# A change to a kernel

A Trainium2 kernel in raw Bass. Each change is traced through the code before it is run; then its result is given, and at the end why.

## The inputs

The reference program's inputs, by name, type and shape:

~~~text
x: float32 [50000, 128]
src: int32 [25000]
dst: int32 [25000]
edge_attr_128: float32 [25000, 128]
L0_gnn_u: float32 [64, 128]
L0_gnn_W0: float32 [128, 384]
L0_gnn_b0: float32 [128]
L0_gnn_W1: float32 [128, 128]
L0_gnn_b1: float32 [128]
L0_gnn_W2: float32 [128, 128]
L0_gnn_b2: float32 [128]
L0_gnn_g0: float32 [128]
L0_gnn_bt0: float32 [128]
L0_gnn_g1: float32 [128]
L0_gnn_bt1: float32 [128]
L0_gnn_g2: float32 [128]
L0_gnn_bt2: float32 [128]
~~~

## The kernel

This version passes the check below. Parts that the changes do not touch are left out, as marked.

~~~python
import math
import concourse.bass as bass
from concourse import mybir
from contextlib import ExitStack
def gnn_resnorm_kernel(nc, x, src, edge_attr, u, W0, b0, W1, b1, W2, b2, g0, bt0, g1, bt1, g2, bt2, table, out):
    fp32, bf16, fp16, i32 = mybir.dt.float32, mybir.dt.bfloat16, mybir.dt.float16, mybir.dt.int32
    ALU = mybir.AluOpType
    ACT = mybir.ActivationFunctionType
    AX = mybir.AxisListType.X
    N, D = x.shape
    E = edge_attr.shape[0]
    P = 128
# ... lines 13 to 16 left out
    NB = NBF + 1
    NT = NB * BI
    HT = 4
    HC = HT * P
    NH = 2 * NB
# ... lines 22 to 27 left out
    RW = D + 1
# ... lines 29 to 38 left out
    PER = 4
    RING = 4
    FAR = 4.0e7
    RG = NT // HT
    RS = 42
# ... lines 44 to 46 left out
    PIECE = [LEVEL[b] // 4 - 2 for b in range(EB)]
    MORE = 10
    XH = NBF + MORE
    NX = NH - XH
    order, xs, pj = [], 0, 0
    for j in range(NH):
        if (2 * xs * (NH - 1) + NX - 1) // (2 * (NX - 1)) == j:
            order.append((2 * xs if xs < NBF - MORE else NHF + xs - (NBF - MORE), xs, None))
            xs += 1
        else:
            k = pj * MORE // XH
            more = (pj + 1) * MORE // XH > k
# ... lines 59 to 68 stand in the diff
    assert N % BI == 0 and NHF % BANKS == 0 and 0 < PL < P and 0 < EPL < P and HT * P == 512
    assert NE - EBF * BI == HT and EBF % RING == 0 and 2 * EBF == NBF and sorted(o[0] for o in order) == list(range(NH)) and NBF % BANKS == 0 and FAR > E * NT + SLOTS
    assert all((b - a) * NT % (ZP * ZT) == 0 for a, b in zip(ZB, ZB[1:]))
    x_full = x[0:NBF * BN, :].rearrange("(g p s i) f -> p s g (i f)", p=P, s=2, i=HT)
    x_last = x[NBF * BN:N, :].rearrange("(p s i) f -> p s (i f)", s=2, i=HT)
    o_full = out[0:NBF * BN, :].rearrange("(g p s i) f -> p s g (i f)", p=P, s=2, i=HT)
    o_last = out[NBF * BN:N, :].rearrange("(p s i) f -> p s (i f)", s=2, i=HT)
    e_full = edge_attr[0:ETF * P, :].rearrange("(p t) f -> p (t f)", p=P)
    e_last = edge_attr[ETF * P:E, :]
    src_full = src[0:ETF * P].rearrange("(p t) -> p t", p=P)
    src_last = src[ETF * P:E].rearrange("(p t) -> p t", t=1)
    tab = table[0:SLOTS, :].rearrange("(p j) c -> p (j c)", p=P)
    ctx = ExitStack()
    with ctx:
        def sb(name, shape, dt=fp32, where=ctx):
            return where.enter_context(nc.sbuf_tensor(name, shape, dt))
        def sem(name):
            return ctx.enter_context(nc.semaphore(name))
        ident = sb("ident", [P, P])
        lo1_row = sb("lo1_row", [P, P])
        W0aT = sb("W0aT", [P, P])
        vecs = sb("vecs", [P, 10])
        pick = sb("pick", [3 * RS, RS], bf16)
        rr2 = sb("rr2", [P, HC], bf16)
        stats = sb("stats", [P, NH, 6])
# ... lines 94 to 101 left out
        xr = sb("xr", [P, 4, HC])
        tabr = sb("tabr", [P, PER, HT * RW])
        stage = sb("stage", [P, 2, HC])
        oneh = sb("oneh", [P, 2, HC])
        h_last = tabr[:, 2:4, :].rearrange("p a c -> p (a c)")[:, 0:BI * PL]
        W1T, W2T = oneh[:, 0, 0:P], oneh[:, 0, P:2 * P]
        W1S, W2S = oneh[:, 0, 2 * P:3 * P], oneh[:, 0, 3 * P:4 * P]
        lnst = oneh[:, 1, 0:4 * HT * 6].rearrange("p (a i c) -> p a i c", a=2, i=2 * HT)
        lnm = oneh[:, 1, P:P + 4 * 5 * 2 * HT].rearrange("p (a k i) -> p a k i", a=4, k=5)
        ps = ctx.enter_context(nc.psum_tensor("ps", [P, 8, 512], fp32))
        sa = ExitStack()
        with sa:
            rows = sb("rows", [P, RING, BI, RW], where=sa)
            er = sb("er", [P, 4, BI * D], where=sa)
# ... lines 116 to 123 left out
            before = sb("before", [P, P], bf16, sa)
# ... lines 125 to 134 left out
            dump_i = sb("dump_i", [P, NE], i32, sa)
            dump = sb("dump", [P, NE], fp32, sa)
            posf = sb("posf", [P, BI], fp32, sa)
            most = sb("most", [P, EB * BI], fp32, sa)
            late = sb("late", [P, NE], fp32, sa)
            anylate = sb("anylate", [P, 1], bf16, sa)
            posI = sb("posI", [P, NE], i32, sa)
            zero = sb("zero", [ZP, ZT * RW], fp32, sa)
            wraw = sb("wraw", [P, 3, P], fp32, sa)
            vraw = sb("vraw", [10, P], fp32, sa)
            W0bT = sb("W0bT", [P, P], fp32, sa)
            W0cT = sb("W0cT", [P, P], fp32, sa)
            rcnt = sb("rcnt", [P, NT], fp32, sa)
            rsplit = sb("rsplit", [RG, 3, HC], bf16, sa)
            rleft = sb("rleft", [RG, HC], fp32, sa)
            xT_b = sb("xT_b", [P, HC], fp32, sa)
            tmax = sb("tmax", [P, 1], fp32, sa)
            f_e = sb("f_e", [P, D], fp32, sa)
            f_eT = sb("f_eT", [P, P], fp32, sa)
            f_p = sb("f_p", [P, D], fp32, sa)
            f_key = sb("f_key", [P, 4], fp32, sa)
            f_get = sb("f_get", [P, 1], i32, sa)
            f_put = sb("f_put", [P, 1], i32, sa)
            f_kb = sb("f_kb", [P, P], fp32, sa)
            f_same = sb("f_same", [P, P], fp32, sa)
            f_earlier = sb("f_earlier", [P, P], fp32, sa)
            f_junk = sb("f_junk", [P, P], fp32, sa)
# ... lines 162 to 173 stand in the diff
        zero_done = [sem(f"zero_done{c}") for c in range(len(ZB) - 1)]
        scat_done = [sem(f"scat_done{i}") for i in range(RING)]
# ... lines 176 to 181 stand in the diff
        x_in = [sem(f"x_in{i}") for i in range(4)]
        x2_in = [sem(f"x2_in{i}") for i in range(BANKS)]
        tab_in = [sem(f"tab_in{i}") for i in range(PER + 3)]
        w12_in, w12T_done, w12_ok = sem("w12_in"), sem("w12T_done"), sem("w12_ok")
        out_w = [sem(f"out_w{i}") for i in range(4)]
        iota_ok, zero_ok, tri_ok, ident_ok, srcset = (
            sem("iota_ok"), sem("zero_ok"), sem("tri_ok"), sem("ident_ok"), sem("srcset"))
        wT_done, wT_ready, v_done, v_ready, b0_done, bias_ok = (
            sem("wT_done"), sem("wT_ready"), sem("v_done"), sem("v_ready"), sem("b0_done"), sem("bias_ok"))
        oh_ready, tri_done, rank_ready, cmp_done, pos_ready = (
            sem("oh_ready"), sem("tri_done"), sem("rank_ready"), sem("cmp_done"), sem("pos_ready"))
        eT_done, eT_ready, pj_done, rows_ready = sem("eT_done"), sem("eT_ready"), sem("pj_done"), sem("rows_ready")
        dve_s, ovf_ok, rcnt_ok = sem("dve_s"), sem("ovf_ok"), sem("rcnt_ok")
        posf_ok, late_ok, late_sum, dump_ok = sem("posf_ok"), sem("late_ok"), sem("late_sum"), sem("dump_ok")
        turn = sem("turn")
        act_turn = sem("act_turn")
        xT_done, xT_ready, mx_done, oh0_ready, mz_done, st0 = (
            sem("xT_done"), sem("xT_ready"), sem("mx_done"), sem("oh0_ready"), sem("mz_done"), sem("st0"))
        f_zero, f_in, f_got, f_done = sem("f_zero"), sem("f_in"), sem("f_got"), sem("f_done")
        f_T, f_Tc, f_P, f_Pc, f_keys, f_row, f_idx, f_C, f_sum, fch = (
            sem("f_T"), sem("f_Tc"), sem("f_P"), sem("f_Pc"), sem("f_keys"), sem("f_row"), sem("f_idx"), sem("f_C"),
            sem("f_sum"), sem("fch"))
        f_sameok = sem("f_sameok")
        lna_ready, lnv_ready = sem("lna_ready"), sem("lnv_ready")
        lnrs_ok, lnm1_ok, lnm2_ok, lnm3_ok = sem("lnrs_ok"), sem("lnm1_ok"), sem("lnm2_ok"), sem("lnm3_ok")
        eps_ok = sem("eps_ok")
        mm = [None, sem("mm1"), sem("mm2")]
        hr = [None, sem("hr1"), sem("hr2")]
        stl = [st0, sem("st1"), sem("st2")]
        agg_ok, std_ok, fold_ok, bmm_ok, ac_ok = (
            sem("agg_ok"), sem("std_ok"), sem("fold_ok"), sem("bmm_ok"), sem("ac_ok"))
        part_ok, wsc_ok = sem("part_ok"), sem("wsc_ok")
        y_ready, sum_done, res_ready, lnst_ok, lnv_ok, lnsd_ok, lnr_ok = (
            sem("y_ready"), sem("sum_done"), sem("res_ready"), sem("lnst_ok"), sem("lnv_ok"), sem("lnsd_ok"),
            sem("lnr_ok"))
        def wait(eng, s, n):
            if not (isinstance(n, int) and n <= 0):
                eng.wait_ge(s, n)
        def np_(q):
            return PL if isinstance(q, int) and q >= NHF else P
        def hcol(q):
            if isinstance(q, int) and q >= NHF:
                return h_last[:, (q - NHF) * HT * PL:(q - NHF + 1) * HT * PL]
            return h[:, bass.ds(q * HC, HC)] if not isinstance(q, int) else h[:, q * HC:(q + 1) * HC]
        def half_of(t):
            return t if t >= NHF else t // 2 + t % 2 * NBF
# ... lines 228 to 231 left out
        def z_free(eng, j):
            if j >= PER:
                n, p = order[j - PER][1:]
                eng.wait_ge(z_out if n is None else hx_ready, (p if n is None else n) + 1)
        def zcol(q):
            if isinstance(q, int):
                if q < AHEAD:
                    return xr[:, q, :] if q < PER else tabr[:, q - PER, 0:HC]
                return h[:, (q - AHEAD) * HC:(q - AHEAD + 1) * HC]
            return h[:, bass.ds((q - AHEAD) * HC, HC)]
        def x2_there(eng, q, s):
            eng.wait_ge(x2_in[s], 16 * (q // BANKS + 1) if isinstance(q, int) else 2 * (q - s) + 16)
        def halves(eng, step, peel=1, per=PER):
# ... lines 245 to 249 left out
            for q in range(NHF - per, NH):
                step(q, q % per)
        def halves_in_two(eng, step, cut, between, peel=1):
            for q in range(peel * PER):
                step(q, q % PER)
            for a, b in ((peel, cut // PER), (cut // PER, NHF // PER - 1)):
                with eng.Fori(a, b) as it:
                    for s in range(PER):
                        step(it * PER + s, s)
                if b == cut // PER:
                    between()
            for q in range(NHF - PER, NH):
                step(q, q % PER)
        def dve_adds(s):
            return s % PER == 3
# ... lines 265 to 289 left out
        def clear(eng, c, done):
            for a, b in ((ZB[c], ZB[c + 1]), (P - ZB[c + 1], P - ZB[c])):
                v = table[a * NT:b * NT, :].rearrange("(p k j) c -> p k (j c)", p=ZP, j=ZT)
                eng.dma_start(v, zero[:].unsqueeze(1).to_broadcast([ZP, (b - a) * NT // (ZP * ZT), ZT * RW])).then_inc(done, 16)
# ... lines 294 to 303 left out
        def _(sp):
# ... lines 305 to 308 left out
            def load_edges(b, r):
                wait(sp, eT_done, 2 * (b - 3))
                if last_block(b):
                    sp.dma_start(er[:, r, 0:(HT - 1) * D], e_full[:, b * BN:b * BN + (HT - 1) * D]).then_inc(e_in[r], 16)
                    sp.dma_start(er[0:EPL, r, (HT - 1) * D:HT * D], e_last).then_inc(e_in[r], 16)
# ... lines 314 to 316 left out
            def load_px(i, s):
                wait(sp, px_T, i - 3)
                if isinstance(i, int):
                    sp.dma_start(xr[:, s, :], x_full[:, px_half(i) // NBF, px_half(i) % NBF, :]).then_inc(px_in[s], 16)
                else:
                    sp.dma_start(xr[:, s, :], x_full[:, 1, bass.ds(i, 1), :]).then_inc(px_in[s], 16)
# ... lines 323 to 334 left out
            for i in range(PER):
# ... lines 336 to 339 left out
            def feed(b, r_):
# ... lines 341 to 344 left out
                if with_x:
                    load_px(i, (2 * (r_ - XLAG) + 4) % PER)
                if not (isinstance(b, int) and b + RING >= EB):
                    load_edges(b + RING, r_)
                if with_x:
                    load_px(i + 1, (2 * (r_ - XLAG) + 5) % PER)
# ... lines 351 to 354 left out
            for i in range(2 * (EBF - XLAG) + 4, XH):
                load_px(i, i % PER)
            def load_x(n):
                if n < NX:
                    wait(sp, xT_done, n - 1)
                    t, s = order[xat[n]][0], n % 2
                    if t >= NHF:
                        sp.dma_start(xr[0:PL, s, :], x_last[:, t - NHF, :]).then_inc(x_in[s], 16)
                    else:
                        sp.dma_start(xr[:, s, :], x_full[:, 0, t // 2, :]).then_inc(x_in[s], 16)
            def load_table(j):
                if j < NH:
                    wait(sp, mz_done, tbefore[j] + 1)
                    n, t = HT * RW, order[j][0]
                    sp.dma_start(tplace[tslot[j]], tab[:, t * n:(t + 1) * n]).then_inc(tab_in[tslot[j]], 16)
            sp.wait_ge(px_T, XH)
            load_x(0)
            load_x(1)
            sp.wait_ge(rsplit_ok, 1)
            sp.wait_ge(rr2_ok, 1)
            for t in range(0, RG, RS):
# ... lines 376 to 381 stand in the diff
                wait(sp, f_done, 16 * t)
                v = e_last if isinstance(t, int) else e_full[:, bass.ds(t * D, D)]
                sp.dma_start(f_e[0:p, :], v).then_inc(f_in, 16)
            rebuild(sp, fetch)
            sp.wait_ge(px_Mc, XH)
# ... lines 387 to 394 stand in the diff
                for i in range(PER + 3, NH):
                    if tbefore[i] == j:
# ... lines 397 to 402 stand in the diff
            def rows_of(full, last, q, k):
                if isinstance(q, int):
                    return last[:, q % 2, :] if q >= NHF else full[:, q // NBF, q % NBF, :]
                return full[:, k, bass.ds(q - k * NBF, 1), :]
            def load_x2(q, s, k=None):
                wait(sp, y_ready, q - AHEAD + 1)
                if dve_adds(s) and not (isinstance(q, int) and q < BANKS):
                    sp.wait_ge(res_ready, (q - 11) // PER + 1)
                sp.dma_start(zcol(q)[0:np_(q), :], rows_of(x_full, x_last, q, k)).then_inc(x2_in[s], 16)
            def store(q, s, k=None):
                applied(sp, (q, s % 2))
                sp.dma_start(rows_of(o_full, o_last, q, k), zcol(q)[0:np_(q), :]).then_inc(out_w[s], 16)
            sp.wait_ge(mz_done, NH)
            sp.wait_ge(add_done, XH)
            for q in range(PER):
                load_x2(q, q)
            sp.wait_ge(w12T_done, 1)
            for q in range(PER, AHEAD):
                load_x2(q, q)
            def move(q, s, k=None):
                if not (isinstance(q, int) and q + AHEAD >= NH):
                    load_x2(q + AHEAD, (s + AHEAD) % BANKS, k)
                if not (isinstance(q, int) and q < BEHIND):
                    store(q - BEHIND, (s - BEHIND) % PER, k)
# ... lines 427 to 434 left out
            for q in range(NHF, NH + BEHIND):
                if q < NH:
                    move(q, q % BANKS)
                else:
                    store(q - BEHIND, (q - BEHIND) % PER)
            for s in range(PER):
                sp.wait_ge(out_w[s], 16 * len(range(s, NH, PER)))
        @block.gpsimd
        def _(pool):
            nc.gpsimd.memset(srcI[:, ETF:NE], 0).then_inc(srcset, 1)
            nc.gpsimd.iota(iot[:], [[1, NT]], base=0, channel_multiplier=0).then_inc(iota_ok, 1)
            nc.gpsimd.iota(pidx_i[:], [[0, 1]], base=0, channel_multiplier=1).then_inc(iota_ok, 1)
            nc.gpsimd.iota(dump_i[:], [[P, NE]], base=SLOTS, channel_multiplier=1).then_inc(dump_ok, 1)
# ... lines 448 to 467 left out
            def gather_scatter(t, p):
                pool.wait_ge(f_zero, 16 * NZ)
                wait(pool, f_done, 16 * t)
                pool.wait_ge(f_idx, t + 1)
                pool.sem_inc(turn, 1)
                pool.indirect_dma_start(out=f_old[0:p, :], out_offset=None, in_=table[0:SLOTS, :],
                                        in_offset=bass.IndirectOffsetOnAxis(ap=f_get[0:p, 0:1], axis=0)).then_inc(f_got, 16)
                pool.wait_ge(f_sum, t + 1)
                pool.sem_inc(turn, 1)
                pool.indirect_dma_start(out=table[:, :], out_offset=bass.IndirectOffsetOnAxis(ap=f_put[0:p, 0:1], axis=0),
                                        in_=f_new[0:p, :], in_offset=None).then_inc(f_done, 16)
            pool.wait_ge(ovf_ok, 1)
            with pool.If(pool.value_load(ovf[0:1, 0:1], min_val=0, max_val=1)):
                for r_ in range(RING):
                    pool.wait_ge(scat_done[r_], scattered(r_))
# ... lines 483 to 497 stand in the diff
                ve, vo = lnst[0:pn, r % 2, :, 2], lnst[0:pn, r % 2, :, 5]
                nmean, v, d = (lnm[0:pn, r, i, :] for i in range(3))
                pool.wait_ge(lnst_ok, 2 * k + 2)
                applied(pool, (2 * k - BANKS, 0))
                applied(pool, (2 * k - BANKS + 1, 1))
                pool.sem_inc(turn, 1)
                nc.gpsimd.tensor_tensor(d, me, mo, ALU.subtract)
                nc.gpsimd.tensor_tensor(v, ve, vo, ALU.add)
                nc.gpsimd.tensor_tensor(nmean, me, mo, ALU.add).then_inc(lnm1_ok, 1)
                pool.wait_ge(lnm1_ok, k + 1)
                pool.sem_inc(turn, 1)
                nc.gpsimd.tensor_tensor(d, d, d, ALU.mult)
                nc.gpsimd.tensor_scalar(nmean, nmean, -0.5, None, ALU.mult).then_inc(lnm2_ok, 1)
                pool.wait_ge(lnm2_ok, k + 1)
                pool.sem_inc(turn, 1)
                nc.gpsimd.tensor_scalar(d, d, D / 4.0, None, ALU.mult).then_inc(lnm3_ok, 1)
                pool.wait_ge(lnm3_ok, k + 1)
                pool.sem_inc(turn, 1)
                nc.gpsimd.tensor_tensor(v, v, d, ALU.add).then_inc(lnv_ok, 1)
            def shift(k, r, last):
                pn = PL if last else P
                pool.wait_ge(lnrs_ok, k + 1)
                pool.sem_inc(turn, 1)
                nc.gpsimd.tensor_tensor(lnm[0:pn, r, 4, :], lnm[0:pn, r, 0, :], lnm[0:pn, r, 3, :], ALU.mult).then_inc(lnr_ok, 1)
# ... lines 522 to 533 left out
        def _(act):
            act.wait_ge(wT_done, 1)
            nc.scalar.activation(W0bT[:], ps[:, 4, P:2 * P], ACT.Copy)
            nc.scalar.activation(W0aT[:], ps[:, 4, 0:P], ACT.Copy)
            nc.scalar.activation(W0cT[:], ps[:, 4, 2 * P:3 * P], ACT.Copy).then_inc(wT_ready, 1)
            def e_T(b, k):
                hf, n = 2 * b + k, (HT - 1) * P + tp(b * BI + HT - 1 if last_block(b) else b)
                act.wait_ge(eT_done, hf + 1)
                wait(act, pj_done, hf)
                nc.scalar.activation(stage[:, 0, 0:n], ps[:, 3, 0:n], ACT.Copy).then_inc(eT_ready, 1)
            def e_P(b, r_, k):
                hf = 2 * b + k
                if k == 0:
# ... lines 547 to 550 left out
                    nc.scalar.activation(rows[:, r_, 0:n, D], lo1, ACT.Copy)
                act.wait_ge(pj_done, hf + 1)
                got = ps[:, 5, :].rearrange("e (i f) -> e i f", i=HT)
                if last_block(b):
                    nc.scalar.activation(rows[:, r_, 0:HT - 1, 0:D], got[:, 0:HT - 1, :], ACT.Copy)
                    nc.scalar.activation(rows[0:EPL, r_, HT - 1, 0:D], got[0:EPL, HT - 1, :], ACT.Copy).then_inc(rows_ready, 1)
                else:
                    nc.scalar.activation(rows[:, r_, k * HT:(k + 1) * HT, 0:D], got, ACT.Copy).then_inc(rows_ready, 1)
            def x_T(i, s):
                act.wait_ge(px_T, i + 1)
                wait(act, px_M, i - 1)
                nc.scalar.activation(xT_places[s], ps[:, 4 + 3 * s, :], ACT.Copy).then_inc(px_Tc, 1)
            def x_P(i):
                act.wait_ge(px_M, i + 1)
                nc.scalar.activation(hcol(px_half(i)), ps[:, px_bank(i), :], ACT.Copy).then_inc(px_Mc, 1)
# ... lines 566 to 589 left out
            nc.scalar.activation(vecs[:], ps[:, 7, 0:10], ACT.Copy).then_inc(v_ready, 1)
            act.wait_ge(v_ready, 1)
            act.wait_ge(b0_done, 1)
            nc.scalar.activation(bias[:, 0:1], ps[:, 7, 16:17], ACT.Identity, bias=vecs[:, 1:2]).then_inc(bias_ok, 1)
            def copies(t, p):
                act.wait_ge(f_T, t + 1)
                nc.scalar.activation(f_eT[:, 0:p], ps[:, 3, 0:p], ACT.Copy).then_inc(f_Tc, 1)
                act.wait_ge(f_P, t + 1)
                nc.scalar.activation(f_p[0:p, :], ps[0:p, 5, 0:D], ACT.Copy).then_inc(f_Pc, 1)
            rebuild(act, copies)
            def copy_xT(n):
                act.wait_ge(xT_done, n + 1)
                wait(act, mx_done, n - 1)
                w = HT * np_(order[xat[n]][0])
                nc.scalar.activation(stage[:, n % 2, 0:w], ps[:, XBANK[n % 2], 0:w], ACT.Copy).then_inc(xT_ready, 1)
            def relu_x(j):
                act.wait_ge(mz_done, j + 1)
                t = order[j][0]
# ... lines 608 to 615 stand in the diff
                nc.scalar.activation(v, v, ACT.Relu, bias=bias[:, 0:1]).then_inc(hp_ready, 1)
            act.wait_ge(bias_ok, 1)
            act.wait_ge(rsplit_ok, 1)
            for n, j in enumerate(xat):
                if j < 3:
                    copy_xT(n)
            for j in range(NH + 3):
                if j + 3 in xat:
                    copy_xT(xat.index(j + 3))
                if 0 < j <= NH:
                    t, n, p = order[j - 1]
                    if n is None:
# ... lines 628 to 630 left out
                if j >= 3:
                    t, n, p = order[j - 3]
                    if n is None:
# ... lines 634 to 638 left out
            for l in (1, 2):
                act.wait_ge(fold_ok, l)
                def layer(q, s):
                    act.wait_ge(mm[l], q + 1)
                    pn = np_(q)
                    nc.scalar.activation(hcol(q), ps[:, s, 0:HT * pn], ACT.Relu, bias=bias[:, l:l + 1]).then_inc(hr[l], 1)
# ... lines 645 to 648 left out
            def normalise(q, s):
                wait(act, sum_done, q - 1)
                pn = np_(q)
                nc.scalar.activation(stage[:, s % 2, 0:HT * pn], hcol(q), ACT.Identity,
                                     bias=bn_c[:, 2:3], scale=bn_a[:, 2:3]).then_inc(y_ready, 1)
            def ln_sqrt(q, s):
                act.wait_ge(lnv_ok, pair(q, s) + 1)
                pn, r = np_(q), s // 2
                nc.scalar.activation(lnm[0:pn, r, 2, :], lnm[0:pn, r, 1, :], ACT.Sqrt, bias=eps[0:pn, 0:1],
                                     scale=1.0 / D).then_inc(lnsd_ok, 1)
            def ln_apply(q, s):
                act.wait_ge(lnr_ok, pair(q, s) + 1)
                pn, r = np_(q), s // 2
                for j in range(HT):
                    c, i = slice(j * D, (j + 1) * D), s % 2 * HT + j
# ... lines 664 to 667 left out
            def final(q, s):
                some = lambda k: not (isinstance(q, int) and (q < k or q - k >= NH))
# ... lines 670 to 676 left out
            for q in range(NH, NH + 6):
                final(q, q % BANKS)
        @block.vector
        def _(dve):
            chain = [0]
            def link(ins):
                chain[0] += 1
                ins.then_inc(dve_s, 1)
                dve.wait_ge(dve_s, chain[0])
# ... lines 686 to 692 left out
            link(nc.vector.tensor_copy(pidx[:], pidx_i[:]))
# ... lines 694 to 698 left out
            link(nc.vector.tensor_scalar(t3[:], srcI[:], 3, 127, ALU.logical_shift_right, ALU.bitwise_and))
            nc.vector.tensor_tensor(hiF[:], t1[:], t2[:], ALU.add)
            link(nc.vector.tensor_copy(loF[:], t3[:]))
            def onehot(t, i):
                wait(dve, cmp_done, t - 3)
                r, p = i % 4, tp(t)
                sc = (lambda a: a[0:p, t:t + 1]) if isinstance(t, int) else (lambda a: a[:, bass.ds(t, 1)])
                nc.vector.tensor_scalar(ohh[0:p, r, :], hi_row[0:p, :], sc(hiF), None, ALU.is_equal)
                nc.vector.tensor_scalar(ohl[0:p, r, :], lo_row[0:p, :], sc(loF), None, ALU.is_equal).then_inc(oh_ready, 1)
            def select(t, i, r_):
                p = tp(t)
                dve.wait_ge(tri_done, t + 1)
                nc.vector.tensor_tensor_reduce(out=junk[0:p, i % 2, :], in0=ohh[0:p, i % 4, :], in1=ps[0:p, i % 2, 0:NT],
                                               scale=1.0, scalar=0.0, op0=ALU.mult, op1=ALU.add,
                                               accum_out=rank[0:p, r_ % 2, i:i + 1]).then_inc(rank_ready, 1)
            def slots(b, r_, k, i0=0, i1=BI, before_it=None):
# ... lines 715 to 718 left out
                got, n = rank[:, r_ % 2, own], 4 * (b + 1) if before_it is None else before_it
                if k == 0:
                    dve.wait_ge(rank_ready, b * BI + i1)
                    nc.vector.tensor_tensor(late[:, cols], got, most[:, cols], ALU.is_gt).then_inc(posf_ok, 1)
                    nc.vector.scalar_tensor_tensor(out=even(posf[:, own]), in0=even(got), scalar=float(NT),
                                                   in1=even(hiF[:, cols]), op0=ALU.mult, op1=ALU.add).then_inc(posf_ok, 1)
                    nc.vector.scalar_tensor_tensor(out=odd(posf[:, own]), in0=odd(got), scalar=float(-NT),
                                                   in1=odd(hiO[:, cols]), op0=ALU.mult, op1=ALU.add).then_inc(posf_ok, 1)
                elif k == 1:
                    dve.wait_ge(posf_ok, n + 3)
                    nc.vector.scalar_tensor_tensor(out=posf[:, own], in0=late[:, cols], scalar=FAR, in1=posf[:, own],
                                                   op0=ALU.mult, op1=ALU.add).then_inc(posf_ok, 1)
# ... lines 731 to 734 left out
            nc.vector.tensor_scalar(ident[:], lo_row[:], pidx[:, 0:1], None, ALU.is_equal).then_inc(ident_ok, 1)
            onehot(1, 1)
            nc.vector.tensor_scalar(lo1F[:], loF[:], 1.0, None, ALU.add).then_inc(lo1_ok, 1)
            nc.vector.tensor_scalar(hiO[:], hiF[:], float((P - 1) * NT), None, ALU.add)
            dve.wait_ge(ident_ok, 1)
            some = [ident[0:3 * RS, k * RS:(k + 1) * RS] for k in range(3)]
            link(nc.vector.tensor_tensor(pick[:], some[0], some[1], ALU.add))
            nc.vector.tensor_tensor(pick[:], pick[:], some[2], ALU.add).then_inc(pick_ok, 1)
            dve.wait_ge(dump_ok, 2)
            nc.vector.tensor_copy(dump[:], dump_i[:])
            link(nc.vector.memset(most[:, 0:HT], ZB[1] - 0.5))
# ... lines 746 to 750 left out
            def rank_block(b, r_):
                for i in range(tiles_of(b)):
# ... lines 753 to 760 left out
                    if first_block(b) and i == HT - 1:
                        for k in range(3):
                            slots(0, 0, k, 0, HT, 0)
                        nc.vector.tensor_scalar(f_earlier[:], lo_row[:], pidx[:, 0:1], None, ALU.is_lt)
                        nc.vector.tensor_scalar(lo1_row[:], lo_row[:], 1.0, None, ALU.add)
            blocks(dve, rank_block)
            for k in range(3):
                slots(EBF, EBF % RING, k, 0, HT)
            link(nc.vector.tensor_reduce(tmax[:], late[:], axis=AX, op=ALU.max))
            nc.vector.tensor_copy(anylate[:], tmax[:]).then_inc(late_ok, 1)
            dve.wait_ge(cmp_done, NE)
            dve.wait_ge(late_sum, 1)
            nc.vector.tensor_scalar(ovf[:], ps[:, 3, 0:1], 0.5, None, ALU.is_gt).then_inc(ovf_ok, 1)
            link(nc.vector.tensor_scalar(rcnt[:], ps[:, 2, 0:NT], 1.0, None, ALU.max))
            nc.vector.reciprocal(rcnt[:], rcnt[:]).then_inc(rcnt_ok, 1)
            dve.wait_ge(rT_done, 1)
            link(nc.vector.tensor_copy(rsplit[:, 0, :], ps[0:RG, 0, :]))
# ... lines 778 to 784 stand in the diff
                    ins.then_inc(fch, 1)
                    dve.wait_ge(fch, t * 6 + k)
                wait(dve, f_done, 16 * t)
                key = f_key[0:p, 0:1]
                then(nc.vector.tensor_scalar(key, col(loF), float(NT), None, ALU.mult), 1)
                then(nc.vector.tensor_tensor(key, key, col(hiF), ALU.add), 2)
                nc.vector.tensor_copy(f_get[0:p, :], key)
                nc.vector.tensor_scalar(f_kb[0:p, :], lo1_row[0:p, :], 0.0, key, ALU.mult, ALU.add).then_inc(f_keys, 1)
                dve.wait_ge(f_row, t + 1)
                then(nc.vector.tensor_scalar(f_same[0:p, 0:p], ps[0:p, 6, 0:p], key, None, ALU.is_equal), 3)
                nc.vector.tensor_tensor(f_junk[0:p, 0:p], f_same[0:p, 0:p], f_earlier[0:p, 0:p], ALU.mult).then_inc(f_sameok, 1)
                dve.wait_ge(f_sameok, t + 1)
                then(nc.vector.tensor_reduce(f_key[0:p, 1:2], f_junk[0:p, 0:p], axis=AX, op=ALU.max), 4)
                then(nc.vector.tensor_scalar(f_key[0:p, 2:3], key, -1.0, dump[0:p, 0:1], ALU.mult, ALU.add), 5)
                then(nc.vector.tensor_tensor(f_key[0:p, 3:4], f_key[0:p, 1:2], f_key[0:p, 2:3], ALU.mult), 6)
                nc.vector.tensor_tensor(f_put[0:p, :], f_key[0:p, 3:4], key, ALU.add).then_inc(f_idx, 1)
                dve.wait_ge(f_got, 16 * (t + 1))
                dve.wait_ge(f_C, t + 1)
                nc.vector.tensor_scalar(f_new[0:p, D:RW], col(loF), 1.0, None, ALU.add)
                nc.vector.tensor_tensor(f_new[0:p, 0:D], ps[0:p, 7, 0:D], f_old[0:p, 0:D], ALU.add).then_inc(f_sum, 1)
# ... lines 805 to 818 stand in the diff
                dst = stats[:, i, :] if isinstance(i, int) else stats[:, bass.ds(i, 1), :].rearrange("p a c -> p (a c)")
                nc.vector.bn_stats(dst, hcol(q)).then_inc(stl[l], 1)
            def gather_first(l):
                both = stats[:, PART - 1, :].rearrange("p (a c) -> p c a", a=2)
                dve.wait_ge(stl[l], PART)
                link(nc.vector.bn_aggr(agg[:], stats[:, 0:PART, :].rearrange("p a c -> p (a c)")))
                nc.vector.memset(both[:, 0, :], PART * HC / 2.0)
                nc.vector.tensor_copy(both[:, 1, :], agg[:, 0:1].to_broadcast([P, 2]))
                nc.vector.tensor_scalar(both[:, 2, :], agg[:, 1:2].to_broadcast([P, 2]), PART * HC / 2.0, None,
                                        ALU.mult).then_inc(part_ok, 1)
            done, left = [0], []
            def stat0(j):
                t, n, p = order[j]
                stat(0, half_of(t), done[0], hp_ready if n is None else hx_ready, (p if n is None else n) + 1)
# ... lines 833 to 836 left out
            for j in range(NH + 5):
                if j + 2 < NH:
                    onehots(j + 2)
                if 3 <= j < NH + 3 and order[j - 3][1] is not None:
                    left.append(j - 3)
                if j >= 5 and order[j - 5][1] is None:
                    left.append(j - 5)
                room = NH if j >= NH else 2 if order[j][1] is not None else len(left) > 1
# ... lines 845 to 849 left out
            def batchnorm(l, W=None, WS=None):
                dve.wait_ge(stl[l], NH)
                dve.wait_ge(part_ok, l + 1)
                link(nc.vector.bn_aggr(agg[:], stats[:, PART - 1:NH, :].rearrange("p a c -> p (a c)")))
                nc.vector.tensor_scalar(bn_t[:], agg[:, 1:2], EPS, None, ALU.add).then_inc(agg_ok, 1)
                dve.wait_ge(std_ok, l + 1)
                link(nc.vector.reciprocal(bn_std[:], bn_std[:]))
                link(nc.vector.tensor_tensor(bn_a[:, l:l + 1], bn_std[:], vecs[:, 4 + 2 * l:5 + 2 * l], ALU.mult))
                if W is not None:
                    nc.vector.tensor_scalar(WS, W, bn_a[:, l:l + 1], None, ALU.mult).then_inc(wsc_ok, 1)
                link(nc.vector.tensor_tensor(bn_t[:], agg[:, 0:1], bn_a[:, l:l + 1], ALU.mult))
                nc.vector.tensor_tensor(bn_c[:, l:l + 1], vecs[:, 5 + 2 * l:6 + 2 * l], bn_t[:], ALU.subtract).then_inc(ac_ok, 1)
            dve.wait_ge(w12T_done, 1)
            nc.vector.tensor_copy(oneh[:, 0, 0:2 * P], ps[:, 0, 0:2 * P]).then_inc(w12_ok, 1)
            dve.wait_ge(w12_ok, 1)
            for l, W, WS in ((1, W1T, W1S), (2, W2T, W2S)):
                batchnorm(l - 1, W, WS)
                dve.wait_ge(bmm_ok, l)
                nc.vector.tensor_tensor(bias[:, l:l + 1], ps[:, 7, 0:1], vecs[:, 1 + l:2 + l], ALU.add).then_inc(fold_ok, 1)
                halves_in_two(dve, lambda q, s: stat(l, q, q, hr[l]), PART, lambda: gather_first(l))
            batchnorm(2)
            def residual(q, s):
# ... lines 872 to 874 left out
                nc.vector.tensor_tensor(z, ps[0:np_(q), s, :], z, ALU.add).then_inc(res_ready, 1)
            def stats_may(q, s):
                if dve_adds(s):
                    dve.wait_ge(res_ready, (q - 3) // PER + 1)
                else:
                    dve.wait_ge(sum_done, q + 1)
                wait(dve, lnm1_ok, pair(q - 2, s))
            def ln_stats(q, s):
                pn = np_(q)
                z = zcol(q) if dve_adds(s) else ps[:, s, :]
                for j in range(HT):
                    last = nc.vector.bn_stats(lnst[0:pn, s // 2 % 2, s % 2 * HT + j, :], z[0:pn, j * D:(j + 1) * D])
# ... lines 887 to 891 left out
            def ln_apply(q, s):
                dve.wait_ge(lnr_ok, pair(q, s) + 1)
                pn, r = np_(q), s // 2
                for j in range(HT):
                    c, i = slice(j * D, (j + 1) * D), s % 2 * HT + j
                    v = zcol(q)[0:pn, c]
                    last = nc.vector.tensor_scalar(v, v if dve_adds(s) else ps[0:pn, s, c], lnm[0:pn, r, 3, i:i + 1], lnm[0:pn, r, 4, i:i + 1], ALU.mult, ALU.add)
                last.then_inc(lnv_ready, 1)
            def final(q, s):
                some = lambda k: not (isinstance(q, int) and (q < k or q - k >= NH))
# ... lines 902 to 912 left out
            for q in range(NH, NH + 4):
                final(q, q % BANKS)
        @block.tensor
        def _(pe):
# ... lines 917 to 929 left out
            def transpose_e(b, k, r_):
# ... lines 931 to 934 left out
                wait(pe, eT_ready, hf)
                for i in range(HT):
                    c, p = (k * HT + i) * D, tp(b * BI + i)
                    last = nc.tensor.transpose(ps[:, 3, i * P:i * P + p], er[0:p, r_, c:c + D], ident[0:p, 0:p])
                last.then_inc(eT_done, 1)
            def project_e(b, k, tiles=range(HT)):
                hf = 2 * b + k
                if 0 in tiles:
                    pe.wait_ge(eT_ready, hf + 1)
                    wait(pe, rows_ready, hf)
                for i in tiles:
                    p = tp(b * BI + i)
                    last = nc.tensor.matmul(ps[0:p, 5, i * D:(i + 1) * D], stage[:, 0, i * P:i * P + p], W0bT[:],
# ... lines 948 to 950 left out
            def transpose_x(i, s):
                pe.wait_ge(px_in[s], 16 * (i // PER + 1) if isinstance(i, int) else 4 * (i - s) + 16)
                wait(pe, px_Tc, i - 1)
                for j in range(HT):
                    last = nc.tensor.transpose(ps[:, 4 + 3 * (s % 2), j * P:(j + 1) * P], xr[:, s, j * D:(j + 1) * D], ident[:])
                last.then_inc(px_T, 1)
            def project_x(i, s, parts=range(2)):
                if 0 in parts:
                    pe.wait_ge(px_Tc, i + 1)
                    wait(pe, px_Mc, i - (isinstance(i, int) and i > 2 * (EBF - XLAG)))
                    if isinstance(i, int) and i == 2 * (EBF - XLAG) + 1:
                        pe.wait_ge(rows_ready, 2 * EBF + 1)
                for k in parts:
                    c = slice(k * HC // 2, (k + 1) * HC // 2)
# ... lines 965 to 981 left out
            def block_work(b, r_):
                one, two = range(HT // 2), range(HT // 2, HT)
                x, x0 = 2 * (b - XLAG), 2 * (r_ - XLAG) % PER
# ... lines 985 to 1013 left out
                if last_block(b):
                    for i in range(x + 1, XH):
                        transpose_x(i, i % PER)
# ... lines 1017 to 1030 left out
            def turn_counts():
                pe.wait_ge(rcnt_ok, 1)
                for a in range(HT):
                    last = nc.tensor.transpose(ps[0:RG, 0, a * P:(a + 1) * P], rcnt[:].rearrange("p (t a) -> p a t", a=HT)[:, a, :], ident[:])
                last.then_inc(rT_done, 1)
            pe.wait_ge(tri_ok, 1)
            blocks(pe, block_work)
            setup_v()
            pe.wait_ge(rows_ready, 2 * EBF + 1)
            pe.wait_ge(px_Mc, XH)
            def xT(n):
                s = n % 2
                pe.wait_ge(x_in[s], 16 * (n // 2 + 1))
                wait(pe, xT_ready, n - 1)
                pn = np_(order[xat[n]][0])
                for i in range(HT):
                    last = nc.tensor.transpose(ps[:, XBANK[s], i * pn:(i + 1) * pn], xr[0:pn, s, i * D:(i + 1) * D],
# ... lines 1048 to 1056 stand in the diff
                pn, s = np_(t), j % PER
                z_free(pe, j)
                if n is not None:
                    pe.wait_ge(xT_ready, n + 1)
                    nc.tensor.matmul(ps[:, 4 + s, 0:HT * pn], W0aT[:], stage[:, n % 2, 0:HT * pn], start=True, stop=False,
                                     skip_group_check=True).then_inc(mx_done, 1)
                pe.wait_ge(oh0_ready, j + 1)
                for i in range(HT):
                    last = nc.tensor.matmul(ps[:, 4 + s, i * pn:(i + 1) * pn], tplace[tslot[j]][:, i * RW:i * RW + D],
                                            oplace[oslot[j]][:, i * P:i * P + pn], start=n is None, stop=True, skip_group_check=True)
                last.then_inc(mz_done, 1)
            pe.wait_ge(rcnt_ok, 1)
            def sums(t, p):
                pe.wait_ge(f_in, 16 * (t + 1))
                nc.tensor.transpose(ps[:, 3, 0:p], f_e[0:p, :], ident[0:p, 0:p]).then_inc(f_T, 1)
                pe.wait_ge(f_Tc, t + 1)
                nc.tensor.matmul(ps[0:p, 5, 0:D], f_eT[:, 0:p], W0bT[:], start=True, stop=True).then_inc(f_P, 1)
                pe.wait_ge(f_keys, t + 1)
                nc.tensor.matmul(ps[0:p, 6, 0:p], f_kb[0:p, 0:p], ident[0:p, 0:p], start=True, stop=True).then_inc(f_row, 1)
                pe.wait_ge(f_Pc, t + 1)
                pe.wait_ge(f_idx, t + 1)
                nc.tensor.matmul(ps[0:p, 7, 0:D], f_same[0:p, 0:p], f_p[0:p, :], start=True, stop=True).then_inc(f_C, 1)
            rebuild(pe, sums)
            pe.wait_ge(rsplit_ok, 1)
            pe.wait_ge(bias_ok, 1)
            for n, j in enumerate(xat):
                if j < 3:
# ... lines 1084 to 1093 stand in the diff
                mz(j)
            pe.wait_ge(w12_in, 32)
            pe.wait_ge(xT_ready, NX)
            nc.tensor.transpose(ps[:, 0, 0:P], tabr[:, 0, 0:P], ident[:])
            nc.tensor.transpose(ps[:, 0, P:2 * P], tabr[:, 0, P:2 * P], ident[:]).then_inc(w12T_done, 1)
            pe.wait_ge(w12_ok, 1)
            for l, W, WS in ((1, W1T, W1S), (2, W2T, W2S)):
                pe.wait_ge(wsc_ok, l)
                def layer(q, s):
                    wait(pe, hr[l], q - 3)
                    pn = np_(q)
                    nc.tensor.matmul(ps[:, s, 0:HT * pn], WS, hcol(q), start=True, stop=True).then_inc(mm[l], 1)
# ... lines 1106 to 1109 left out
            pe.wait_ge(hr[2], NH)
# ... lines 1111 to 1128 left out
def kernel(**inputs):
# ... lines 1130 to 1135 left out
    for name in _USED:
        a = _np.ascontiguousarray(inputs[name])
        arrays[f"in_{name}"] = a
        args.append(nc.dram_tensor(f"in_{name}", a.shape, _mybir.dt.from_np(a.dtype), kind="ExternalInput").ap())
    n = inputs["x"].shape[0]
    tiles = (n + 1023) // 1024 * 8
    table = nc.dram_tensor("edge_table", (128 * tiles + 128 * ((inputs["src"].shape[0] + 1023) // 1024 * 8), 129), _mybir.dt.float32, kind="Internal").ap()
    out = nc.dram_tensor("out", inputs["x"].shape, _mybir.dt.float32, kind="ExternalOutput").ap()
# ... lines 1144 to 1146 left out
~~~

## The check

Each version is built for the chip and then run in the instruction-level simulator with its race detector on. The run must end, and the outputs must be finite and agree with the reference within bounds. A version can fail by a data race, a semaphore race, a deadlock, NaN or inf, wrong values, a read of memory that it has not written, or a refusal by the build. The simulator fills memory that was never written with NaN and refuses most reads of bytes that still belong to an earlier tile. The race detector takes semaphore waits and drains, with what follows from them, as order. Queue order serves between TensorE's matmuls and transposes, except in the row-tile case below; on another engine it does not order a compute instruction's write after an earlier compute instruction's read, whatever the distance. It also counts as data races, when nothing orders them, two engines on one PSUM bank and 32-partition quadrant, reads included; two matmuls from different row tiles of one tiling mode into one bank and quadrant; and two Pool instructions in which different Q7 cores both read or both write the same 16 partitions, the cores being counted from each operand's start partition. A wait on an engine's compute instruction covers its earlier compute instructions. Most reads of SBUF or PSUM bytes last written under another tensor's name are refused, padding included.

## Change 1, to the kernel above

~~~diff
--- before.py
+++ after.py
@@ -59,10 +59,12 @@
             order.append((2 * (NBF - MORE + k) if more else 2 * (pj - k) + 1, None, pj))
             pj += 1
     xat = [j for j, o in enumerate(order) if o[1] is not None]
-    KEPT = 6
+    KEPT = 8
     LATE = xat[NBF - MORE - KEPT] - 3
+    spread = [j for j in range(NH) if j >= LATE or order[j][2] is None or order[j][2] % 2]
+    fetched = [j for j in range(NH) if j not in spread]
     tslot = [j % (PER + 3) if j < LATE else j % PER for j in range(NH)]
-    oslot = [j % PER if j < LATE else j % 2 for j in range(NH)]
+    oslot = [j % 3 if j < LATE else j % 2 for j in range(NH)]
     tuse = [tslot[:j].count(k) for j, k in enumerate(tslot)]
     tbefore = [max([i for i in range(j) if tslot[i] == k], default=-1) for j, k in enumerate(tslot)]
     obefore = [max([i for i in range(j) if oslot[i] == k], default=-1) for j, k in enumerate(oslot)]
@@ -162,12 +164,20 @@
             f_old = sb("f_old", [P, RW], fp32, sa)
             f_new = sb("f_new", [P, RW], fp32, sa)
         h = sb("h", [P, NHF * HC])
+        zbuf = xr[:, 3, :]
         extra = h[:, (NBF - MORE - KEPT) * HC:(NBF - MORE) * HC]
         tplace = [tabr[:, k, :] for k in range(PER)] + [extra[:, k * HT * RW:(k + 1) * HT * RW] for k in range(3)]
-        oplace = [oneh[:, k, :] for k in range(2)] + [extra[:, 3 * HT * RW + k * HC:3 * HT * RW + (k + 1) * HC] for k in range(2)]
+        oplace = [oneh[:, k, :] for k in range(2)] + [extra[:, 3 * HT * RW + k * HC:3 * HT * RW + (k + 1) * HC] for k in range(1)]
+        base = 3 * HT * RW + HC
+        rplace = [extra[:, base + k * HC:base + (k + 1) * HC] for k in range(2)]
+        zplace = [zbuf, extra[:, base + 2 * HC:base + 3 * HC]]
+        def zslot(j):
+            return order[j][2] % 2 if j < LATE else 0
+        def zlast(j):
+            return max([order[i][2] for i in range(j) if order[i][2] is not None and zslot(i) == zslot(j)], default=-1)
+        r_full = nc.dram_tensor("r_full", (RG, HC), fp32, kind="Internal").ap()
         xT_places = (stage[:, 1, :], xT_b[:])
         rr01 = xr[:, 2, :].bitcast(bf16).rearrange("p (a c) -> p a c", a=2)
-        zbuf = xr[:, 3, :]
         def r_rows(t):
             return (rr01[:, t // RS, :] if t // RS < 2 else rr2[:])[0:3 * RS, :]
         w_in, v_in, src_in = sem("w_in"), sem("v_in"), sem("src_in")
@@ -176,6 +186,8 @@
         e_in = [sem(f"e_in{i}") for i in range(4)]
         px_in = [sem(f"px_in{i}") for i in range(4)]
         px_T, px_Tc, px_M, px_Mc, lo1_ok = sem("px_T"), sem("px_Tc"), sem("px_M"), sem("px_Mc"), sem("lo1_ok")
+        rf_out, mul_done = sem("rf_out"), sem("mul_done")
+        rb_in = [sem("rb_in0"), sem("rb_in1")]
         r_in, pick_ok, rr2_ok = sem("r_in"), sem("pick_ok"), sem("rr2_ok")
         rT_done, rsplit_ok, rb_done = sem("rT_done"), sem("rsplit_ok"), sem("rb_done")
         z_out, add_done, hx_ready, hp_ready = sem("z_out"), sem("add_done"), sem("hx_ready"), sem("hp_ready")
@@ -376,6 +388,7 @@
                 n = min(RS, RG - t)
                 for k in range(3):
                     sp.dma_start(r_rows(t)[k * RS:k * RS + n, :], rsplit[t:t + n, k, :]).then_inc(r_in, 16)
+            sp.dma_start(r_full, rleft[:]).then_inc(rf_out, 16)
             for r_ in range(RING):
                 sp.wait_ge(scat_done[r_], scattered(r_))
             def fetch(t, p):
@@ -387,8 +400,16 @@
             for j in range(PER):
                 load_table(j)
             sp.wait_ge(r_in, 16 * 9)
+            sp.wait_ge(rf_out, 16)
+            sp.wait_ge(bias_ok, 1)
+            def load_r(k):
+                wait(sp, mul_done, k - 1)
+                t = order[fetched[k]][0]
+                sp.dma_start(rplace[k % 2], r_full[t:t + 1, :].to_broadcast([P, HC])).then_inc(rb_in[k % 2], 16)
+            load_r(0)
             for j in range(PER, PER + 3):
                 load_table(j)
+            load_r(1)
             for n in range(len([j for j in xat if j < 3])):
                 load_x(n + 2)
             for j in range(NH):
@@ -397,6 +418,8 @@
                         load_table(i)
                 if j + 3 in xat:
                     load_x(xat.index(j + 3) + 2)
+                if j - 3 in fetched and fetched.index(j - 3) + 2 < len(fetched):
+                    load_r(fetched.index(j - 3) + 2)
             sp.wait_ge(mz_done, NHF + 1)
             sp.dma_start(tabr[:, 0, 0:P], W1).then_inc(w12_in, 16)
             sp.dma_start(tabr[:, 0, P:2 * P], W2).then_inc(w12_in, 16)
@@ -483,15 +506,22 @@
                 for c in range(len(ZB) - 1):
                     clear(pool, c, f_zero)
             rebuild(pool, gather_scatter)
-            def add0(t, p):
+            def add0(j):
+                t, n, p = order[j]
                 pool.wait_ge(z_out, p + 1)
+                z, v = zplace[zslot(j)], hcol(half_of(t))
+                if j in fetched:
+                    k = fetched.index(j)
+                    pool.wait_ge(rb_in[k % 2], 16 * (k // 2 + 1))
+                    pool.sem_inc(turn, 1)
+                    nc.gpsimd.tensor_tensor(z, z, rplace[k % 2], ALU.mult).then_inc(mul_done, 1)
+                    pool.wait_ge(mul_done, k + 1)
                 pool.sem_inc(turn, 1)
-                v = hcol(half_of(t))
-                nc.gpsimd.tensor_tensor(v, v, zbuf, ALU.add).then_inc(add_done, 1)
+                nc.gpsimd.tensor_tensor(v, v, z, ALU.add).then_inc(add_done, 1)
             pool.wait_ge(px_Mc, XH)
-            for t, n, p in order:
-                if n is None:
-                    add0(t, p)
+            for j in range(NH):
+                if order[j][1] is None:
+                    add0(j)
             def moments(k, r, last):
                 pn = PL if last else P
                 me, mo = lnst[0:pn, r % 2, :, 1], lnst[0:pn, r % 2, :, 4]
@@ -608,8 +638,8 @@
                 nc.scalar.activation(hcol(half_of(t)), ps[:, 4 + j % PER, 0:HT * np_(t)], ACT.Relu, bias=bias[:, 0:1]).then_inc(hx_ready, 1)
             def take_z(j, p):
                 act.wait_ge(mz_done, j + 1)
-                wait(act, add_done, p)
-                nc.scalar.activation(zbuf, ps[:, 4 + j % PER, :], ACT.Copy).then_inc(z_out, 1)
+                wait(act, add_done, zlast(j) + 1)
+                nc.scalar.activation(zplace[zslot(j)], ps[:, 4 + j % PER, :], ACT.Copy).then_inc(z_out, 1)
             def relu_p(t, p):
                 act.wait_ge(add_done, p + 1)
                 v = hcol(half_of(t))
@@ -778,7 +808,8 @@
             link(nc.vector.tensor_tensor(rleft[:], ps[0:RG, 0, :], rsplit[:, 0, :], ALU.subtract))
             link(nc.vector.tensor_copy(rsplit[:, 1, :], rleft[:]))
             link(nc.vector.tensor_tensor(rleft[:], rleft[:], rsplit[:, 1, :], ALU.subtract))
-            nc.vector.tensor_copy(rsplit[:, 2, :], rleft[:]).then_inc(rsplit_ok, 1)
+            link(nc.vector.tensor_copy(rsplit[:, 2, :], rleft[:]))
+            nc.vector.tensor_copy(rleft[:], ps[0:RG, 0, :]).then_inc(rsplit_ok, 1)
             def merge(t, p):
                 col = (lambda a: a[0:p, t:t + 1]) if isinstance(t, int) else (lambda a: a[:, bass.ds(t, 1)])
                 def then(ins, k):
@@ -805,14 +836,20 @@
             rebuild(dve, merge)
             def onehots(j):
                 dve.wait_ge(tab_in[tslot[j]], 16 * (tuse[j] + 1))
-                dve.wait_ge(rb_done, j + 1)
                 wait(dve, mz_done, obefore[j] + 1)
+                if j in fetched:
+                    keys = tplace[tslot[j]].rearrange("p (i c) -> p i c", i=HT)[:, :, D:RW].to_broadcast([P, HT, P])
+                    nc.vector.tensor_tensor(oplace[oslot[j]].rearrange("p (i c) -> p i c", i=HT),
+                                            lo1_row[:].unsqueeze(1).to_broadcast([P, HT, P]), keys, ALU.is_equal).then_inc(oh0_ready, 1)
+                    return
+                bank = 1 + spread.index(j) % 2
+                dve.wait_ge(rb_done, spread.index(j) + 1)
                 pn = np_(order[j][0])
                 for i in range(HT):
                     c = slice(i * P, i * P + pn)
                     last = nc.vector.scalar_tensor_tensor(
                         out=oplace[oslot[j]][:, c], in0=lo1_row[:, 0:pn], scalar=tplace[tslot[j]][:, i * RW + D:(i + 1) * RW],
-                        in1=ps[:, 1 + j % 2, c], op0=ALU.is_equal, op1=ALU.mult)
+                        in1=ps[:, bank, c], op0=ALU.is_equal, op1=ALU.mult)
                 last.then_inc(oh0_ready, 1)
             def stat(l, q, i, ready, n=None):
                 dve.wait_ge(ready, i + 1 if n is None else n)
@@ -1048,9 +1085,11 @@
                                                ident[0:pn, 0:pn])
                 last.then_inc(xT_done, 1)
             def spread_r(j):
-                wait(pe, oh0_ready, j - 1)
+                k = spread.index(j)
+                if k >= 2:
+                    pe.wait_ge(oh0_ready, spread[k - 2] + 1)
                 t = order[j][0]
-                nc.tensor.matmul(ps[:, 1 + j % 2, :], pick[:, t % RS:t % RS + 1].to_broadcast([3 * RS, P]), r_rows(t),
+                nc.tensor.matmul(ps[:, 1 + k % 2, :], pick[:, t % RS:t % RS + 1].to_broadcast([3 * RS, P]), r_rows(t),
                                  start=True, stop=True).then_inc(rb_done, 1)
             def mz(j):
                 t, n, p = order[j]
@@ -1084,10 +1123,11 @@
                     xT(n)
             pe.wait_ge(pick_ok, 1)
             pe.wait_ge(r_in, 16 * 9)
-            spread_r(0)
-            spread_r(1)
+            for j in (0, 1):
+                if j in spread:
+                    spread_r(j)
             for j in range(NH):
-                if j + 2 < NH:
+                if j + 2 in spread:
                     spread_r(j + 2)
                 if j + 3 in xat:
                     xT(xat.index(j + 3))
~~~

### Trace

1. Hunks in order.
 - Constants: `KEPT` 6 to 8, `LATE` follows, lists `spread` and `fetched`, `oslot` modulo 3.
 - Layout: `oplace` loses an entry. `rplace` (2), `zplace` (2), `zslot`, `zlast` and the DRAM tensor `r_full` are added.
 - Semaphores: `rf_out`, `mul_done`, `rb_in`.
 - SP: a DMA `rleft` to `r_full`; waits on `rf_out` and `bias_ok`; `load_r`.
 - Pool: `add0` multiplies before it adds.
 - ACT: `take_z` alternates places.
 - DVE: `rleft` is rewritten with the raw reciprocals; `onehots` has an unscaled branch.
 - PE: `spread_r` is indexed by `spread`.

2. Sizes. Nine `r_in` transfers mean three chunks of 42, so RG is 85 to 126. `NBF % BANKS == 0` leaves NBF of 48 or 56 if BANKS is 8; take 48 as the example: NH = 98, XH = 58, NX = 40. The x entries then fall at j = 0, 2, 5, 7, 10, so order is x0, p0, x1, p1, p2, x2, p3. Fetched starts with j = 1 (p0), 4 (p2). p1 at j = 3 is in `spread`.

3. Does `extra` hold everything? 3*4*129 = 1548 columns, one `oplace` gives base 2060, two `rplace` 3084, one `zplace` 3596. The slice has 8*512 = 4096. It fits, and `h` does not grow.

4. Arithmetic of a fetched half. `r_full` row t is `ps[0:RG, 0, :]` row t, the sum that the three `rsplit` parts stand for, in the column order `spread_r` uses. The unscaled one-hot times the table gives the sum, and `z * rplace` scales each column. Every fetched t is a full half, because the t ≥ NHF entries carry an n. The sum precedes the multiplication by the mean factor, so values agree.

5. Operands. `keys` is [P, 4, 1] broadcast to [P, 4, P]; `lo1_row` is unsqueezed and broadcast; all are SBUF operands from partition 0. The Pool multiply has SBUF operands only. Both DMAs are plain fp32 copies, in `load_r` with the source row repeated. These are legal.

6. `rb_in` and `rplace`. `load_r(0)` and `load_r(1)` fill slots 0 and 1. `load_r(2)` waits `mul_done` ≥ 1, and Pool waits `rb_in[0]` ≥ 16 for k = 0, then ≥ 32 for k = 2. The next increment of a slot comes only after the multiply that passed the old wait, so no two transfers mix counts. The last k has no successor, by `+ 2 < len(fetched)`.

7. Pool chain. The add waits `mul_done` ≥ k + 1 after the multiply, so the read of `z` is ordered. `take_z` waits `zlast(j) + 1`: p0 and p1 wait nothing, p2 waits 1, p3 waits 2. After `LATE` every p uses slot 0, and `zlast` takes the latest slot-0 p. The reuse is ordered.

8. PE and DVE. `spread_r` with k ≥ 2 waits for the one-hot of `spread[k-2]`, which read the same bank. `onehots` waits `rb_done` at its spread index. For j = 2 the index is 1, `rb_done` ≥ 2. `oplace` modulo 3 waits `mz_done` of j - 3. A needed item never has a larger j than the PE instruction that waits, and PE issues what that item needs earlier, so no cycle appears. SP's `load_r` at j waits on the multiply of j - 3, whose matmul precedes mz(j).

9. End of the extra region. `LATE = xat[30] - 3`. ACT writes half 30 for j = xat[30], and before that waits `add_done` for earlier p entries through `relu_p`, so far as the printed lag of 3 shows. The lines between are left out. Pool's last reads of `rplace` and `zplace[1]` appear covered.

10. Start of the extra region. `h` is allocated after `sa` closes, so it lies on the `sa` tensors, among them `rleft`. The new DMA `sp.dma_start(r_full, rleft[:])` reads `rleft` late. Who waits for `rf_out`? Only SP, after `load_table(0..3)` has been issued. That protects `load_r` and tables 4 to 6. Does it protect the others that write `extra`?

11. DVE `onehots(2)` writes `oplace[2]`, in `extra`. Its waits are `tab_in[2]`, `rb_done` ≥ 2, and no `mz_done`. `rb_done` follows PE's `r_in` wait, so `rsplit` is covered. `tab_in[2]` belongs to a DMA issued after the `rleft` DMA, but the Trainium skill says that DMAs through the same engine or queue are not ordered, and only the completion semaphore orders them. No chain reaches `rf_out`. ACT's first write of `zplace[1]` at j = 3 is equally free of it.

12. Do the bytes meet? In `h`, with NBF = 48, `extra` starts at 61440. `oplace[2]` is bytes 67632 to 69680, `zplace[1]` 73776 to 75824. `rows` and `er` take 32896. The printed tensors from `dump_i` to `posI` take about 4000, `wraw` to `W0cT` 3072, `rcnt` 1568, `rsplit` 3072, then `rleft` 2048. The left-out one-hot and index tensors look like 15 to 17 KB, and `zero` is ZT * 516 bytes with ZT not shown. This puts `rleft` near 60300 plus the size of `zero`. About 8900 bytes follow it, and the p halves start at 38*2048 = 77824, so `rleft` starts no later than about 68900.

13. The two would overlap for a `rleft` start above 65584, that is a `zero` of roughly 5 to 9 KB. Under about 5 KB, `rleft` lies under `tplace[4]` and `tplace[5]`, whose loads do follow `rf_out`. `zplace[1]` lies beyond `rleft`. The added `bias_ok` wait hints that `W0cT` reaches into the enlarged region. `rleft` starts 4640 bytes after `W0cT` ends, so in that case it would start above 66080 and meet `oplace[2]`. ZT is not printed, so this stays probable and not certain.

14. Weighing. Values, slot counts, semaphores and operand rules hold. The one open place is the DMA read of `rleft` against the DVE write of `oplace[2]` at j = 2: nothing orders them, and only the unseen layout could keep them apart. The forecast leans to a data race there, with a pass nearly as likely.

Verdict before the run: it fails with a data race (chance of passing: 47 in 100).

### Result

The version passed the check. It also gave the right result on a Trainium2 chip.

## Why change 1 passed

A near version failed with a data race:

~~~text
RaceCondition: Single-core race (core 0)
WRITE(h) without proper synchronization with prior op READ(W0cT) which is PE instruction #1339, but this WRITE is only synchronized with PE instructions through #1337. The current op is SDMA packets on HWDGE queue of SP (qSPDynamicHW) engines 0,1,2,3,4,5,6,7,8,9,10,11,12,13,14,15 (#144 on engine 0).
Prior Instruction I-7842 :  PE Matmult wait:S[v_ready]>=1 out=[dt.float32@ps_set+3600:[[4096, 128], [1, 1]]] in=[dt.float32@vecs_set:[[10, 128], [1, 1]], dt.float32@W0cT_set:[[128, 128], [1, 128]]] start_tensor_calc=True stop_tensor_calc=True tile_size=(128, 128) tile_position=(0, 0)  update:S[b0_done]++1
[cut]
~~~

From that version to this one:

~~~diff
--- before.py
+++ after.py
@@ -150,5 +150,4 @@
             rsplit = sb("rsplit", [RG, 3, HC], bf16, sa)
             rleft = sb("rleft", [RG, HC], fp32, sa)
-            rfull = sb("rfull", [RG, HC], fp32, sa)
             xT_b = sb("xT_b", [P, HC], fp32, sa)
             tmax = sb("tmax", [P, 1], fp32, sa)
@@ -390,5 +389,5 @@
                 for k in range(3):
                     sp.dma_start(r_rows(t)[k * RS:k * RS + n, :], rsplit[t:t + n, k, :]).then_inc(r_in, 16)
-            sp.dma_start(r_full, rfull[:]).then_inc(rf_out, 16)
+            sp.dma_start(r_full, rleft[:]).then_inc(rf_out, 16)
             for r_ in range(RING):
                 sp.wait_ge(scat_done[r_], scattered(r_))
@@ -403,4 +402,5 @@
             sp.wait_ge(r_in, 16 * 9)
             sp.wait_ge(rf_out, 16)
+            sp.wait_ge(bias_ok, 1)
             def load_r(k):
                 wait(sp, mul_done, k - 1)
@@ -805,10 +805,10 @@
             nc.vector.reciprocal(rcnt[:], rcnt[:]).then_inc(rcnt_ok, 1)
             dve.wait_ge(rT_done, 1)
-            nc.vector.tensor_copy(rfull[:], ps[0:RG, 0, :])
             link(nc.vector.tensor_copy(rsplit[:, 0, :], ps[0:RG, 0, :]))
             link(nc.vector.tensor_tensor(rleft[:], ps[0:RG, 0, :], rsplit[:, 0, :], ALU.subtract))
             link(nc.vector.tensor_copy(rsplit[:, 1, :], rleft[:]))
             link(nc.vector.tensor_tensor(rleft[:], rleft[:], rsplit[:, 1, :], ALU.subtract))
-            nc.vector.tensor_copy(rsplit[:, 2, :], rleft[:]).then_inc(rsplit_ok, 1)
+            link(nc.vector.tensor_copy(rsplit[:, 2, :], rleft[:]))
+            nc.vector.tensor_copy(rleft[:], ps[0:RG, 0, :]).then_inc(rsplit_ok, 1)
             def merge(t, p):
                 col = (lambda a: a[0:p, t:t + 1]) if isinstance(t, int) else (lambda a: a[:, bass.ds(t, 1)])
~~~

The change enlarges `extra` downwards (`KEPT` 6 to 8), so its start falls by 4096 bytes. `h` lies over the freed `sa` tensors, and the new bytes reach `W0cT`.

The near version's message names the pair of names: an SP DMA writing `h` against the PE matmul that reads `W0cT` and updates `b0_done`. SP was ordered only through PE #1337, and that matmul is #1339.

The passing version adds `sp.wait_ge(bias_ok, 1)` before `load_r(0)` and tables 4 to 6. ACT executes `act.wait_ge(b0_done, 1)` before the activation that increments `bias_ok`, so SP now waits for the read. `rfull` was declared after `W0cT`, so removing it likely moved nothing there. The DMA is likely a table load into `tplace[4]` or `tplace[5]`; the message does not name the line.

The early read of `rleft` is covered too. DMA page: the semaphore increment is a strongly ordered write, landing after every earlier write from that SDMA engine. The 128-partition table loads use all 16 engines, so a full `tab_in[2]` implies that the earlier `r_full` transfer has landed and `rleft` has been read.

The deciding rule, that a reuse needs a wait chain from the old read, comes from the message and the code.

The trace in hindsight. Step 11 went wrong: "No chain reaches `rf_out`." It took "not ordered" between DMAs as the whole rule. The ordering needed there runs through `tab_in[2]`, incremented by a later SP load over all 16 engines; the strongly ordered increment on each engine follows that engine's earlier writes. The `rleft` transfer and, after it, the `load_table` calls are both printed on SP, so the chain was visible. The same chain, through `tab_in[3]`, covers the first write of `zplace[1]`. Step 14 repeats the error with "nothing orders them, and only the unseen layout could keep them apart".

Step 13 met the real risk only as a hint: "The added `bias_ok` wait hints that `W0cT` reaches into the enlarged region." It did not follow the last PE read of `W0cT` through `b0_done` and `bias_ok` to SP, though ACT's wait and increment are printed. Its "`rleft` lies under `tplace[4]` and `tplace[5]`" also leaves out `tplace[6]` (bytes 65568 to 67632), which a start above 63520 reaches; that load follows `rf_out` too.

Step 12's "About 8900 bytes follow it" is off: the printed tensors after `rleft` total 6692 bytes, or 8740 with `rleft` itself. With NBF = 48 its start is bounded near 69084.

To carry over. When a reused region grows over older tensors, follow each old tensor's last read through a wait to the new writer. For a DMA read, check whether a later DMA on the same queue and engines gives that wait by its strongly ordered semaphore increment.
